# A change to a kernel

A Trainium2 kernel in raw Bass. Each change is traced through the code before it is run; then its result is given, and at the end why.

## The inputs

From the reference program:

~~~python
kernel_name = 'mk_sandwich_d1_jaxref_r4_72d827'
_drawn_inputs = setup_inputs
def setup_inputs(seed: int=0):
    np.random.seed(seed)
    _w = jnp.asarray
    def _L0_attn_setup():
        import jax, jax.numpy as jnp
        import numpy as np
        D_MODEL = 256
        NUM_HEADS = 16
        D_H = D_MODEL // NUM_HEADS
        BATCH, SEQ = (4, 512)
        key = jax.random.key(seed)
        kx, kq, kk, kv, ko = jax.random.split(key, 5)
        sigma = (2.0 / (D_MODEL + D_MODEL)) ** 0.5
        def trunc(k):
            return jax.random.truncated_normal(k, -3.0, 3.0, (D_MODEL, D_MODEL), dtype=jnp.float32) * sigma
        return {'x': jax.random.normal(kx, (BATCH, SEQ, D_MODEL), dtype=jnp.float32), 'Wq': trunc(kq), 'Wk': trunc(kk), 'Wv': trunc(kv), 'Wo': trunc(ko)}
    _L0_attn_in = _L0_attn_setup()
    def _L0_ffn_setup():
        import jax, jax.numpy as jnp
        import numpy as np
        ALPHA = 1.702
        LIMIT = 7.0
        TOP_K = 2
        key = jax.random.key(seed)
        ks = jax.random.split(key, 4)
        B, S, H, E, I = (2, 256, 256, 8, 512)
        return {'hidden_states': jax.random.normal(ks[0], (B, S, H), jnp.float32), 'router_weight': jax.random.normal(ks[1], (E, H), jnp.float32), 'router_bias': jnp.zeros((E,), jnp.float32), 'gate_up_proj': jax.random.normal(ks[2], (E, H, 2 * I), jnp.float32) * 0.02, 'gate_up_bias': jnp.zeros((E, 2 * I), jnp.float32), 'down_proj': jax.random.normal(ks[3], (E, I, H), jnp.float32) * 0.02, 'down_bias': jnp.zeros((E, H), jnp.float32)}
    _L0_ffn_in = _L0_ffn_setup()
    _d = {'L0_attn_x': _L0_attn_in['x'], 'L0_attn_Wq': _L0_attn_in['Wq'], 'L0_attn_Wk': _L0_attn_in['Wk'], 'L0_attn_Wv': _L0_attn_in['Wv'], 'L0_attn_Wo': _L0_attn_in['Wo'], 'L0_ffn_router_weight': _L0_ffn_in['router_weight'], 'L0_ffn_router_bias': _L0_ffn_in['router_bias'], 'L0_ffn_gate_up_proj': _L0_ffn_in['gate_up_proj'], 'L0_ffn_gate_up_bias': _L0_ffn_in['gate_up_bias'], 'L0_ffn_down_proj': _L0_ffn_in['down_proj'], 'L0_ffn_down_bias': _L0_ffn_in['down_bias']}
    _x0 = _d['L0_attn_x']
    _d['L0_attn_x'] = jax.random.normal(jax.random.fold_in(jax.random.key(seed), 1), (8, 1024, 256), dtype=_x0.dtype)
    del _x0
    return _d
def setup_inputs(seed=0):
    import zlib
    import numpy as np
    out = dict(_drawn_inputs(seed))
    spreads = {'L0_ffn_router_bias': (0.0, 0.486),
     'L0_ffn_gate_up_bias': (0.0, 0.1),
     'L0_ffn_down_bias': (0.0, 0.1)}
    factors = {}
    for name, (base, spread) in spreads.items():
        noise = np.random.default_rng([zlib.crc32(name.encode()), seed]).standard_normal(out[name].shape)
        drawn = base * np.exp(spread * noise) if base else spread * noise
        out[name] = jnp.asarray(drawn.astype(out[name].dtype))
    for name, factor in factors.items():
        out[name] = (out[name] * factor).astype(out[name].dtype)
    return out
~~~

## The kernel

This version passes the check below. Parts that the changes do not touch are left out, as marked.

~~~python
from contextlib import ExitStack
import concourse.bass as bass
from concourse import mybir
ALU = mybir.AluOpType
ACT = mybir.ActivationFunctionType
AX = mybir.AxisListType
F32 = mybir.dt.float32
BF16 = mybir.dt.bfloat16
I32 = mybir.dt.int32
U32 = mybir.dt.uint32
P = 128
QUAD = 32
B, S, D = 8, 1024, 256
T = B * S
H, DH = 16, 16
KT = D // P
# ... lines 17 to 20 left out
E, I = 8, 512
TOPK = 2
# ... lines 23 to 29 left out
ROW = D + 5
REGION = T + P
TILES = T * TOPK // P + E
DUMMY = E * REGION
SPARE = 12
# ... lines 35 to 48 left out
class Marks:
# ... lines 50 to 54 left out
    def wait(self, engine):
        engine.wait_ge(self.sem, self.start + self.n)
def due(starts, offset, slot):
    return [n for n, start in enumerate(starts) if start + offset == slot]
def attention_layer(nc, x, wq_t, wk_t, wv_t, wo_t, router_t, router_bias, qk_parts, v_aug, o_t, rden, x1, xs, acc, consts, ident_b, after,
                    kept, expert_weights, w_dn_in, biases_in):
    HEADS, QUADS = B * H, B * H // 4
    SETS, AHEAD = 3, 6
    MAXC = [(i, k0, min(HALF, (i + 1) * P - k0)) for i in range(SB) for k0 in range(0, (i + 1) * P, HALF)]
    EXPC = [(j, q0 := max(j * P, bank * HALF), (bank + 1) * HALF - q0)
            for bank in range(2) for j in range(SB) if j * P < (bank + 1) * HALF]
    NM, NE = len(MAXC), len(EXPC)
# ... lines 67 to 70 left out
    DIAGONAL = [c for c, (j, q0, w) in enumerate(EXPC) if q0 == j * P]
    ND = len(DIAGONAL)
    PAIRS, PER = T // 256, 4
    WIDE = 2 * P
    HEAD_SLOTS = NM // 4
    BEGIN = -AHEAD * HEAD_SLOTS
    EARLY = 4
# ... lines 78 to 97 stand in the diff
    with ExitStack() as ctx:
        def sb(name, shape, dt=F32):
            return ctx.enter_context(nc.sbuf_tensor(name, shape, dt))
        def sem(name):
            return ctx.enter_context(nc.semaphore(name))
        space, w_dn, b_dn, b_gu, gate_up_bias, down, down_bias = expert_weights
        w_qk = space[:, 0:1024].rearrange("p (k n) -> p k n", k=KT)
        w_v = space[:, 1024:1536].rearrange("p (k n) -> p k n", k=KT)
        ax = space[:, 1536:2560].rearrange("p (u c d) -> p u c d", u=2, c=2)
        xn = space[:, 2560:3072].rearrange("p (c d) -> p c d", c=2)
        xn_t = space[:, 3072:4096].rearrange("p (u k t) -> p u k t", u=2, k=KT)
# ... lines 109 to 122 left out
        blank = sb("blank", [P, 1024])
# ... lines 124 to 129 left out
        w_o = sb("w_o", [P, KT, D])
        w_r = sb("w_r", [P, KT, E])
        bias_r = sb("bias_r", [P, E])
        o_in = sb("o_in", [P, 2, KT, WIDE])
        den = sb("den", [P, 2, H * WIDE // P])
        rd_in = sb("rd_in", [P, 2, KT, WIDE])
        cx = sb("c_x", [P, 2, 2, D])
        y = sb("c_y", [P, 2, 2, D])
        x1_sb = sb("x1_sb", [P, 2, 2, D])
        h = sb("c_h", [P, 2, 2 * PER, ROW])
        h_t = sb("h_t", [P, KT, WIDE])
# ... lines 141 to 146 left out
        logits = sb("logits", [P, 2, 2 * PER, E])
        top = sb("top", [P, 2, 2 * PER, E])
        top_at = sb("top_at", [P, 2, 2 * PER, E], U32)
        diff = sb("diff", [P, 2 * PER, E])
        ex = sb("ex", [P, 2 * PER, E])
        total = sb("total", [P, 2 * PER])
        rtotal = sb("rtotal", [P, 2 * PER])
        at_f = sb("at_f", [P, 2 * PER, TOPK])
        hot = sb("hot", [P, 2 * PER, TOPK, E])
        sels = {n: sb(f"sel{n}", [P, n + 1, E], BF16) for n in (4, 2 * PER)}
        pos = sb("pos", [P, 2 * PER, E])
        prod = sb("prod", [P, 2 * PER, TOPK, E])
        slot_f = sb("slot_f", [P, 2 * PER * TOPK])
        slot_i = sb("slot_i", [P, 2, 2 * PER * TOPK], I32)
        zero_at = sb("zero_at", [P, E], I32)
        count = sb("count", [P, E])
        above = sb("above", [P, E, T // P])
# ... lines 164 to 190 left out
        o_loads = [sem(f"o_loads{u}") for u in range(2)]
        den_in, rd_out, rd_loads, cx_in = ([sem(f"{n}{u}") for u in range(2)] for n in ("den_in", "rd_out", "rd_loads", "cx_in"))
        c_den, c_on, c_w, c_raw, c_st, c_agg, c_varred, c_negated, c_rooted, c_shifted = (sem("c_" + n) for n in (
            "den", "on", "w", "raw", "st", "agg", "var", "neg", "root", "shift"))
        c_yn, c_x1, c_hn, c_tps, c_ht, c_r, c_lg, c_top, c_ix = (sem("c_" + n) for n in (
            "yn", "x1", "hn", "tps", "ht", "r", "lg", "top", "ix"))
        g_ex_in, g_ex, g_at, g_hot, g_sel, g_k, g_pos, g_base, g_total, g_rtotal, g_row, g_prod, g_slot_f, g_slots = (sem("g_" + n) for n in (
            "ex_in", "ex", "at", "hot", "sel", "k", "pos", "base", "total", "rtotal", "row", "prod", "slot_f", "slots"))
        x1_out = [sem(f"x1_out{u}") for u in range(2)]
        scattered = [sem(f"scattered{u}") for u in range(2)]
        base_set, sel_set, zero_at_ready, zeros_out, chain = (sem("g_" + n) for n in ("base_set", "sel_set", "zero_at", "zeros", "chain"))
# ... lines 202 to 205 left out
        o_v = o_t.rearrange("(b t q) (s z d) (j c) -> b j t z q s d c", b=B, t=KT, s=4, z=2, c=WIDE)[:, :, :, 0]
        den_v = o_t.rearrange("(b q) (s r) (j c n) -> b j r q s c n", b=B, s=4, j=PER, n=H * WIDE // P)[:, :, DH]
        def w_view(bank):
            return bank.rearrange("p (c d) -> p c d", c=2)
        def ring_of(g):
            b, first = GROUPS[g][0] // PER, GROUPS[g][0] % PER * 2
# ... lines 212 to 217 stand in the diff
            def load_heads(quad):
                b, s, u, row = quad // 4, quad % 4, quad % SETS, 0
                for z, often in ((0, 3), (1, 2), (2, 1)):
                    for k in range(often):
                        rows = slice(row, row + DH)
# ... lines 223 to 226 left out
                        row += DH
# ... lines 228 to 231 left out
            for j, w in enumerate((wq_t, wk_t)):
# ... lines 233 to 238 left out
            sp.dma_start(acc[0:P], blank[:, 0:D]).then_inc(acc_zero, 16)
            sp.dma_start(xs[DUMMY:DUMMY + SPARE * P].rearrange("(c p) d -> p c d", p=P),
                         blank[:, 0:ROW].unsqueeze(1).broadcast_to([P, SPARE, ROW])).then_inc(acc_zero, 16)
            for g in SLOTS:
                quad, c = divmod(g, NE)
                for a in due(A_AT, 9, g):
                    u, b, j = a % 2, a // PER, a % PER
# ... lines 246 to 252 left out
                for a in pairs_due(-1, -9, g):
                    if a + 2 < PAIRS:
                        sp.wait_ge(a_xn, a + 1)
                        sp.dma_start(ax[:, a % 2], x_v[a + 2]).then_inc(ax_in[a % 2], 16)
                if g == BEGIN:
                    for u in range(2):
                        sp.wait_ge(qk_out[u], EARLY // 2 * Q_STORES * 16)
                        sp.wait_ge(v_out[u], EARLY // 2 * 16)
                    for early in range(SETS):
# ... lines 262 to 272 stand in the diff
                        sp.wait_ge(c_on, r - 1)
                    for t in range(KT):
                        sp.dma_start(rd_in[:, u, t], rden[r, t * 8:(t + 1) * 8].unsqueeze(1).broadcast_to([8, DH, WIDE])).then_inc(rd_loads[u], 16)
                    if r >= 2:
                        sp.wait_ge(c_x1, r - 1)
                    sp.dma_start(cx[:, u], x_v[r]).then_inc(cx_in[u], 16)
                if 0 < quad and quad + 2 < QUADS and c == 0:
                    for u in range(2):
                        sp.wait_ge(qk_out[u], ((quad + 2) // 4 + 1) * PER // 2 * Q_STORES * 16)
                    sp.wait_ge(e_done, quad * NE * 4)
                    load_heads(quad + 2)
                if 0 <= quad < QUADS and c == 6:
                    sp.wait_ge(o_copied, 2 * quad + 1)
                    sp.dma_start(o_t[quad, :, 0:HALF], ot[:, 0]).then_inc(o_out[0], 16)
                if 0 < quad <= QUADS and c == 2:
                    sp.wait_ge(o_copied, 2 * quad)
                    sp.dma_start(o_t[quad - 1, :, HALF:S], ot[:, 1]).then_inc(o_out[1], 16)
                    if quad + 2 < QUADS:
                        for u in range(2):
                            sp.wait_ge(v_out[u], ((quad + 2) // 4 + 1) * PER // 2 * 16)
                        load_values(quad + 2)
# ... lines 294 to 300 stand in the diff
                        sp.wait_ge(rd_out[u], r // 2 * 16)
                    sp.dma_start(den[:, u], den_v[b, j]).then_inc(den_in[u], 16)
                    if r >= 2:
                        sp.wait_ge(c_w, r - 1)
                    for t in range(KT):
                        sp.dma_start(o_in[:, u, t], o_v[b, j, t]).then_inc(o_loads[u], 16)
                for r in due(C_AT, 9, g):
                    sp.wait_ge(c_x1, r + 1)
                    sp.dma_start(x1_v[r], x1_sb[:, r % 2]).then_inc(x1_out[r % 2], 16)
                if g == NE * 27:
                    for u in range(2):
                        sp.wait_ge(qk_out[u], PAIRS // 2 * Q_STORES * 16)
                        sp.wait_ge(v_out[u], PAIRS // 2 * 16)
                    sp.wait_ge(a_v, PAIRS)
                    for e in range(E):
                        sp.dma_start(w_dn[:, e], down[e].rearrange("(k p) n -> p k n", p=P)).then_inc(w_dn_in, 16)
# ... lines 317 to 328 stand in the diff
            sp.wait_ge(acc_zero, 10 * 16)
            sp.wait_ge(zeros_out, E * 16)
        @block.gpsimd
        def _(pool):
            pool.memset(blank[:], 0.0).then_inc(blank_set, 1)
# ... lines 334 to 342 left out
            for g in SLOTS:
                if 0 <= g < NE * QUADS and g % NE in DIAGONAL:
                    quad, c = divmod(g, NE)
# ... lines 346 to 355 left out
                if part == 2 and 1 <= head <= HEADS:
                    n = head - 1
                    slot = n % (SETS * 4)
                    pool.wait_ge(rows_sb, n + 1)
                    pool.dma_start(qs[ROWS:ROWS_M, slot], mrow[:]).then_inc(rows_in, 16)
                for a in pairs_due(-4, -14, g):
# ... lines 362 to 365 left out
                    pool.tensor_tensor(a_var[:, u], a_mv[:, u, :, 1], consts["eps"][:, 0:2], ALU.add).then_inc(a_varred, 1)
                    pool.tensor_tensor(a_minus[:, u], a_mv[:, u, :, 0], consts["minus"][:, 0:2], ALU.mult).then_inc(a_negated, 1)
                    pool.wait_ge(a_varred, a + 1)
                    pool.tensor_tensor(a_rstd[:, u], a_var[:, u], consts["power"][:, 0:2], ALU.pow).then_inc(a_rooted, 1)
# ... lines 370 to 382 stand in the diff
                            pool.wait_ge(c_yn if k == 0 else c_hn, r - 1)
                        pool.tensor_tensor(c_var[:, k, u], c_mv[:, k, u, :, 1], consts["eps"][:, 0:2], ALU.add).then_inc(c_varred, 1)
                        pool.tensor_tensor(c_minus[:, k, u], c_mv[:, k, u, :, 0], consts["minus"][:, 0:2], ALU.mult).then_inc(c_negated, 1)
                        pool.wait_ge(c_varred, n + 1)
                        pool.tensor_tensor(c_rstd[:, k, u], c_var[:, k, u], consts["power"][:, 0:2], ALU.pow).then_inc(c_rooted, 1)
# ... lines 388 to 394 stand in the diff
                    if r >= 2:
                        pool.wait_ge(x1_out[u], r // 2 * 16)
                        pool.wait_ge(c_hn, r - 1)
                    pool.tensor_tensor(x1_sb[:, u], y[:, u], cx[:, u], ALU.add).then_inc(c_x1, 1)
# ... lines 399 to 402 left out
                for i in due(S_AT, 0, g):
                    n, k = SCATTERS[i]
# ... lines 405 to 407 left out
                    pool.indirect_dma_start(out=xs, out_offset=bass.IndirectOffsetOnAxis(slot_i[:, half, first * TOPK + k:first * TOPK + k + 1], 0),
                                            in_=h[:, half, first + k // TOPK], in_offset=None).then_inc(scattered[half], 16)
        @block.vector
        def _(dve):
# ... lines 412 to 414 left out
            for e in range(E):
                last = dve.memset(base[:, e:e + 1], float(e * REGION))
            last.then_inc(base_set, 1)
            def maximum(m):
# ... lines 419 to 423 left out
                if k0 + w == (i + 1) * P:
                    if m >= RJ:
                        dve.wait_ge(s_cmax, m - RJ + 1)
                    dve.tensor_tensor_reduce(summed[:, m % RJ, 0:w], ps_s[:, m % RS, 0:w], after[:, HALF - w:HALF], 1.0, LOWEST,
                                             ALU.add, ALU.max, dst).then_inc(s_cmax, 1)
# ... lines 429 to 446 left out
            def choose(n, q):
# ... lines 448 to 450 left out
                if q == 0:
                    dve.wait_ge(c_ix, GROUPS[n][-1] + 1)
# ... lines 453 to 456 left out
                    dve.tensor_copy(at_f[:, 0:tiles], top_at[:, half, rows, 0:TOPK]).then_inc(g_at, 1)
                elif q == 1:
# ... lines 459 to 461 left out
                    for k in range(TOPK):
# ... lines 463 to 465 left out
                elif q == 2:
                    dve.wait_ge(g_hot, n + 1)
                    dve.tensor_tensor(sels[tiles][:, 0:tiles], hot[:, 0:tiles, 0], hot[:, 0:tiles, 1], ALU.add).then_inc(g_sel, 1)
            def place(n, q):
                half, first, tiles = ring_of(n)
                rows = slice(first, first + tiles)
                mine = h[:, half, rows]
                b = GROUPS[n][0] // PER
                if q == 0:
                    dve.wait_ge(g_k, n + 1)
                    if n >= 1:
                        dve.wait_ge(g_prod, n)
                    dve.tensor_tensor(pos[:, 0:tiles], ps_w[:, 0:tiles * E].rearrange("p (c e) -> p c e", e=E),
                                      base.unsqueeze(1).broadcast_to([P, tiles, E]), ALU.add).then_inc(g_pos, 1)
                    dve.wait_ge(g_pos, n + 1)
                    dve.tensor_tensor(base, base, ps_w[:, tiles * E:(tiles + 1) * E], ALU.add).then_inc(g_base, 1)
                elif q == 1:
                    for k in range(TOPK):
                        last = dve.tensor_tensor(prod[:, 0:tiles, k], hot[:, 0:tiles, k], pos[:, 0:tiles], ALU.mult)
                    last.then_inc(g_prod, 1)
                    dve.wait_ge(g_ex, n + 1)
                    dve.reduce_sum(total[:, 0:tiles], ex[:, 0:tiles], AX.X).then_inc(g_total, 1)
                elif q == 2:
                    dve.wait_ge(g_prod, n + 1)
                    dve.reduce_sum(slot_f[:, 0:tiles * TOPK], prod[:, 0:tiles].rearrange("p c k e -> p (c k) e"), AX.X).then_inc(g_slot_f, 1)
                    dve.wait_ge(g_total, n + 1)
                    dve.reciprocal(rtotal[:, 0:tiles], total[:, 0:tiles]).then_inc(g_rtotal, 1)
                elif q == 3:
                    dve.tensor_copy(mine[:, :, D + 2:D + 4], at_f[:, 0:tiles])
                    dve.tensor_scalar(mine[:, :, D + 4], consts["place"][:, first:first + tiles], float(b * S), None, ALU.add)
                    dve.wait_ge(g_rtotal, n + 1)
                    dve.tensor_tensor(mine[:, :, D:D + 2], ex[:, 0:tiles, 0:TOPK],
                                      rtotal[:, 0:tiles].unsqueeze(2).broadcast_to([P, tiles, TOPK]), ALU.mult).then_inc(g_row, 1)
                    dve.wait_ge(g_slot_f, n + 1)
                    dve.tensor_copy(slot_i[:, half, first * TOPK:(first + tiles) * TOPK], slot_f[:, 0:tiles * TOPK]).then_inc(g_slots, 1)
            for g in SLOTS:
                for s in range(4):
                    m = (g - BEGIN) * 4 + s
                    if 0 <= m < HEADS * NM + NM and m % NM == ROWS_AT and m >= NM:
                        max_rows(m // NM - 1)
# ... lines 506 to 521 stand in the diff
                            if a >= 1:
                                dve.wait_ge(a_agg, a)
                            for t in range(2):
                                last = dve.bn_stats(a_stats[:, t], ax[:, a % 2, t])
                            last.then_inc(a_st, 1)
                        for r in due(C_AT, 3, g):
# ... lines 528 to 533 left out
                        for r in due(C_AT, 9, g):
                            dve.wait_ge(c_x1, r + 1)
                            if r >= 1:
                                dve.wait_ge(c_agg, MOMENTS.index((r - 1, 1)) + 1)
                            for t in range(2):
                                last = dve.bn_stats(c_stats[:, 1, t], x1_sb[:, r % 2, t])
                            last.then_inc(c_st, 1)
                        for r in due(C_AT, 17, g):
                            half, t = r // PER % 2, r % PER * 2
# ... lines 543 to 545 left out
                            last.then_inc(c_top, 1)
                        for r in due(C_AT, 18, g):
                            half, t = r // PER % 2, r % PER * 2
                            dve.wait_ge(c_top, r + 1)
                            for c in range(t, t + 2):
# ... lines 551 to 565 stand in the diff
                            remainder(a, 1)
                        for a in pairs_due(-5, -15, g):
                            u = a % 2
                            dve.wait_ge(a_st, a + 1)
                            if a >= 2:
                                dve.wait_ge(a_shifted, a - 1)
# ... lines 572 to 579 stand in the diff
                                    dve.wait_ge(c_shifted, MOMENTS.index((r - 2, k)) + 1)
                                for t in range(2):
                                    last = dve.bn_aggr(c_mv[:, k, u, t], c_stats[:, k, t])
                                last.then_inc(c_agg, 1)
                        for r in due(C_AT, 16, g):
                            half, t = r // PER % 2, r % PER * 2
                            dve.wait_ge(c_r, r + 1)
                            dve.tensor_tensor(logits[:, half, t:t + 2], ps_w[:, 0:2 * E].rearrange("p (c e) -> p c e", e=E),
                                              bias_r[:].unsqueeze(1).broadcast_to([P, 2, E]), ALU.add).then_inc(c_lg, 1)
            dve.wait_ge(g_base, len(GROUPS))
            dve.tensor_copy(zero_at[:], base).then_inc(zero_at_ready, 1)
# ... lines 591 to 593 left out
            mark.on(dve.tensor_tensor(above[:], count[:].unsqueeze(2).broadcast_to([P, E, T // P]),
                                      consts["tile_at"][:, 0:T // P].unsqueeze(1).broadcast_to([P, E, T // P]), ALU.is_gt))
# ... lines 596 to 598 left out
            mark.on(dve.tensor_tensor(upto[:], n_tiles[:].unsqueeze(1).broadcast_to([P, E, E]),
                                      consts["not_after"].rearrange("p (e f) -> p e f", f=E), ALU.mult))
            mark.on(dve.tensor_scalar(step[:], n_tiles[:], -float(P), float(REGION), ALU.mult, ALU.add))
# ... lines 602 to 604 left out
            dve.wait_ge(pv_done, QUADS * NE)
# ... lines 606 to 608 left out
            mark.on(dve.tensor_tensor(moved, past, step[:].unsqueeze(1).broadcast_to([P, ENTRIES, E]), ALU.mult))
# ... lines 610 to 613 left out
            mark.on(dve.tensor_tensor(table[:, 0], entry[:, 0], consts["tile_at"], ALU.add))
# ... lines 615 to 617 left out
        def _(act):
            act.preload_act_table(ACT.Exp)
            act.wait_ge(v_ones, 1)
            def exponential(g, s):
                quad, c = divmod(g, NE)
# ... lines 623 to 633 left out
            def head_out(quad, k):
                act.wait_ge(pv_done, quad * NE + (FIRST if k == 0 else NE))
# ... lines 636 to 649 left out
            for g in SLOTS:
                quad, c = divmod(g, NE)
                for s in range(4):
                    if 0 <= g + 1 < NE * QUADS:
# ... lines 654 to 657 left out
                    if s == 1:
                        if 0 <= quad < QUADS and c == FIRST + 1:
                            head_out(quad, 0)
                        if 0 < quad <= QUADS and c == 1:
                            head_out(quad - 1, 1)
                    if s == 2:
                        for a in due(A_AT, 0, g):
# ... lines 665 to 668 left out
                            act.activation(xn_t[:, a % 2], bank.rearrange("p (k t) -> p k t", k=KT), ACT.Copy).then_inc(a_xt, 1)
# ... lines 670 to 696 left out
                        for r in due(C_AT, 1, g):
                            bank = ps_w[:] if r < LATE else ps_s[:, r % 2]
                            act.wait_ge(c_w, r + 1)
                            if r >= 2:
                                act.wait_ge(c_x1, r - 1)
                            act.activation(y[:, r % 2], w_view(bank), ACT.Copy).then_inc(c_raw, 1)
                        for r in due(C_AT, 6, g):
# ... lines 704 to 708 left out
                            last.then_inc(c_yn, 1)
                        for r in due(C_AT, 11, g):
                            u, b = r % 2, r // PER
                            act.wait_ge(c_shifted, MOMENTS.index((r, 1)) + 1)
                            if r % PER == 0 and b >= 2:
                                act.wait_ge(scattered[b % 2], scatters_before(b) * 16)
                            for t in range(2):
                                last = act.activation(h[:, b % 2, r % PER * 2 + t, 0:D], x1_sb[:, u, t], ACT.Identity,
                                                      bias=c_shift[:, 1, u, t:t + 1], scale=c_rstd[:, 1, u, t:t + 1])
                            last.then_inc(c_hn, 1)
                        for r in due(C_AT, 14, g):
                            bank = ps_w[:] if r < LATE else ps_e[:, r % 2]
                            act.wait_ge(c_tps, r + 1)
                            if r >= 1:
                                act.wait_ge(c_r, r)
                            act.activation(h_t[:], bank.rearrange("p (k t) -> p k t", k=KT), ACT.Copy).then_inc(c_ht, 1)
                        for n in groups_due(20, 20, g):
                            tiles = len(GROUPS[n]) * 2
                            act.wait_ge(g_ex_in, n + 1)
# ... lines 728 to 733 stand in the diff
            def bank_free():
                if used:
                    pe.wait_ge(*used[-1])
            def max_scores(m):
                head, c = divmod(m, NM)
                i, k0, w = MAXC[c]
                slot = head % (SETS * 4)
# ... lines 741 to 746 left out
                pe.matmul(ps_s[:, m % RS, 0:w], qs[0:ROWS, slot, i * P:(i + 1) * P], ks[0:ROWS, slot, k0:k0 + w],
# ... lines 748 to 752 left out
            def exp_scores(g, s):
                quad, c = divmod(g, NE)
                slot = quad % SETS * 4 + s
# ... lines 756 to 761 left out
                pe.matmul(ps_e[:, n % RE, 0:w], ks[0:ROWS_M, slot, j * P:(j + 1) * P], qs[0:ROWS_M, slot, q0:q0 + w],
                          start=True, stop=True).then_inc(e_scores, 1)
            def weigh(g):
                quad, c = divmod(g, NE)
# ... lines 766 to 776 left out
                for s in range(4):
                    last = pe.matmul(ps_o[s * QUAD:(s + 1) * QUAD, at:at + w], vs[:, u, j, s], pw[:, (g * 4 + s) % RP, 0:w],
                                     start=(j == 0), stop=(c + 1 in (FIRST, NE)))
                last.then_inc(pv_done, 1)
            def turn_over(a):
# ... lines 782 to 786 left out
                for k in range(KT):
# ... lines 788 to 790 left out
            def q_or_k(a, m, steps):
# ... lines 792 to 803 left out
                for step in steps:
                    w, k = divmod(step, KT)
                    last = pe.matmul(bank[:, w * WIDE:(w + 1) * WIDE], w_qk[:, k, (2 * m + w) * P:(2 * m + w + 1) * P], xn_t[:, u, k],
                                     start=(k == 0), stop=(k == KT - 1))
                if steps[-1] == 3:
                    last.then_inc(a_qk, 1)
            def values(a, t):
# ... lines 811 to 817 left out
                for k in range(KT):
                    last = pe.matmul(bank[:, t * D:(t + 1) * D], xn_t[:, a % 2, k, t * P:(t + 1) * P], w_v[:, k],
                                     start=(k == 0), stop=(k == KT - 1))
                if t == 1:
                    last.then_inc(a_v, 1)
            def project(r, t):
                u = r % 2
                if t == 1:
                    bank = ps_w if r < LATE else ps_s[:, u]
                elif r < LATE:
# ... lines 828 to 830 left out
                else:
                    bank = ps_s[:, u]
                    if r == LATE:
                        pe.wait_ge(s_cmax, HEADS * NM)
                    elif r >= LATE + 2:
# ... lines 836 to 838 left out
                if t == 0:
                    pe.wait_ge(c_on, r + 1)
                for k in range(KT):
                    last = pe.matmul(bank[:, t * D:(t + 1) * D], o_in[:, u, k, t * P:(t + 1) * P], w_o[:, k],
                                     start=(k == 0), stop=(k == KT - 1))
                if t == 1:
                    last.then_inc(c_w, 1)
            def turn_rows(r):
                if r < LATE:
# ... lines 848 to 850 left out
                else:
                    bank = ps_e[:, r % 2]
                    if r == LATE:
                        pe.wait_ge(e_done, NE * QUADS * 4)
                    elif r >= LATE + 2:
                        pe.wait_ge(c_ht, r - 1)
                pe.wait_ge(c_hn, r + 1)
                b, t0 = r // PER, r % PER * 2
                for k in range(KT):
# ... lines 860 to 863 left out
            def route(r, t):
# ... lines 865 to 868 left out
                for k in range(KT):
                    last = pe.matmul(ps_w[:, t * E:(t + 1) * E], h_t[:, k, t * P:(t + 1) * P], w_r[:, k],
                                     start=(k == 0), stop=(k == KT - 1))
                if t == 1:
                    last.then_inc(c_r, 1)
            def rank(n):
                tiles = len(GROUPS[n]) * 2
                sel = sels[tiles]
                bank_free()
                used.append((g_base, n + 1))
                pe.wait_ge(g_sel, n + 1)
                pe.matmul(ps_w[:, 0:(tiles + 1) * E], consts["before_b"], sel[:, 0:tiles + 1].rearrange("p c e -> p (c e)"), start=True, stop=False)
                for f in range(tiles):
                    last = pe.matmul(ps_w[:, (f + 1) * E:(tiles + 1) * E].rearrange("p (c e) -> p c e", e=E), consts["ones_b"],
                                     sel[:, f:f + 1].broadcast_to([P, tiles - f, E]), start=False, stop=(f == tiles - 1))
                last.then_inc(g_k, 1)
            for g in SLOTS:
# ... lines 886 to 890 left out
                for s in range(4):
                    m = (g - BEGIN) * 4 + s
                    if 0 <= m < HEADS * NM:
                        max_scores(m)
                    if NM <= m < HEADS * NM + NM and m % NM == ROWS_AT:
                        max_rows(m // NM - 1)
# ... lines 897 to 903 stand in the diff
                    if s == 1:
                        for a in due(A_AT, 0, g):
                            turn_over(a)
                        for a in due(A_AT, 1, g):
# ... lines 908 to 916 left out
                        for r in due(C_AT, 0, g):
                            project(r, 0)
                        for r in due(C_AT, 1, g):
                            project(r, 1)
                        for r in due(C_AT, 14, g):
# ... lines 922 to 927 stand in the diff
                        for r in due(C_AT, 15, g):
                            route(r, 0)
                if 0 < g <= NE * QUADS:
                    weigh(g - 1)
def expert_stage(nc, xs, acc, gate_up, w_dn, biases, loaded, consts, table, expert_f, load_x1):
    b_gu, b_dn = biases
    weights_in, biases_in = loaded
    with ExitStack() as ctx:
# ... lines 936 to 939 left out
        xin = sb("d_xin", [P, 2, ROW])
        w_gu = sb("w_gu", [P, 2, KT, 2 * I])
        is_it = sb("is_it", [P, 2, TOPK])
        part_of = sb("part_of", [P, 2, TOPK])
        weight = sb("weight", [P, TILES + 3])
        place = sb("place", [P, TILES + 3], I32)
        place_now = sb("place_now", [P, 2], I32)
        pad = sb("d_pad", [P, 1])
        x_t = sb("x_t", [P, 2, KT, P])
# ... lines 949 to 956 left out
        ps_x = ctx.enter_context(nc.psum_tensor("ps_x", [P, KT, P], F32))
# ... lines 958 to 968 left out
        def _(sp):
            def slots(j):
                return sp.value_load(table[0:1, 0, bass.ds(j, 1)], min_val=0, max_val=DUMMY + (SPARE - 1) * P)
            def load(j, u):
                sp.dma_start(xin[:, u], xs[bass.ds(slots(j), P), :]).then_inc(x_in[u], 16)
            def load_weights(n, u):
                e = sp.value_load(table[0:1, 1, bass.ds(n, 1)], min_val=0, max_val=E - 1)
                sp.dma_start(w_gu[:, u:u + 1], gate_up[bass.ds(e, 1)].rearrange("e (k p) n -> p e k n", p=P)).then_inc(w_in[u], 16)
# ... lines 977 to 992 left out
        def _(dve):
            def expert_of(n):
                return dve.value_load(table[0:1, 1, bass.ds(n, 1)], min_val=0, max_val=E - 1)
            def destine(n, i, u):
                dve.wait_ge(x_in[u], i * 16 + 16)
                dve.tensor_scalar(is_it[:, u], xin[:, u, D + 2:D + 4], expert_f[:, bass.ds(n, 1)], None, ALU.is_equal).then_inc(is_ready, 1)
                dve.wait_ge(is_ready, n + 1)
                dve.tensor_tensor(part_of[:, u], is_it[:, u], xin[:, u, D:D + 2], ALU.mult).then_inc(part_ready, 1)
                dve.tensor_tensor(place[:, bass.ds(n, 1)], xin[:, u, D + 4:D + 5], consts["row"], ALU.max).then_inc(taken, 1)
                dve.wait_ge(part_ready, n + 1)
                dve.reduce_sum(weight[:, bass.ds(n, 1)], part_of[:, u], AX.X).then_inc(taken, 1)
            def hidden(n, i, u):
                e = expert_of(n)
                dve.wait_ge(gu_ps, 2 * n + 1)
                for m in range(KI):
                    last = dve.tensor_scalar(gate[:, u, m], ps_g[:, u, 0, m], b_gu[:, bass.ds(e, 1), m], LIMIT, ALU.add, ALU.min)
# ... lines 1009 to 1011 left out
                for m in range(KI):
                    last = dve.tensor_scalar(up[:, m], ps_g[:, u, 1, m], b_gu[:, bass.ds(e, 1), KI + m], LIMIT + 1, ALU.add, ALU.min)
# ... lines 1014 to 1016 left out
                dve.scalar_tensor_tensor(mid[:], up[:], 1 - LIMIT, gate[:, u], ALU.max, ALU.mult).then_inc(mid_ready, 1)
                dve.wait_ge(mid_ready, n + 1)
                dve.wait_ge(sig_ready, n + 1)
                dve.tensor_tensor(act_h[:, u], mid[:], sig[:, u], ALU.mult).then_inc(act_ready, 1)
            def bias_rows(n, u):
# ... lines 1022 to 1024 left out
                dve.tensor_tensor(biased[:, u], ps_y[:, u, 0:D], b_dn[:, bass.ds(e, 1)], ALU.add).then_inc(y_biased, 1)
            dve.wait_ge(biases_in, 2 * 16)
            dve.tensor_scalar(b_gu[:, :, KI:2 * KI], b_gu[:, :, KI:2 * KI], 1.0, None, ALU.add).then_inc(one_more, 1)
# ... lines 1028 to 1036 left out
        def _(act):
# ... lines 1038 to 1048 left out
            for pairs in (range(0, T // P), range(T // P, TILES // 2)):
                with act.Fori(pairs.start, pairs.stop) as i:
                    if pairs.start == 0:
                        load_x1(act, i)
                    for u in range(2):
# ... lines 1054 to 1059 left out
                        act.activation(y[:, u], biased[:, u], ACT.Copy, scale=weight[:, bass.ds(n, 1)]).then_inc(y_ready, 1)
        @block.gpsimd
        def _(pool):
            def prepare(n, u):
                pool.wait_ge(y_ready, n + 3)
                pool.tensor_tensor(place_now[:, u:u + 1], place[:, bass.ds(n, 1)], consts["zero"].bitcast(I32), ALU.add).then_inc(place_ready, 1)
                pool.wait_ge(place_ready, n + 1)
                pool.wait_ge(carried, n + 1)
                pool.tensor_tensor(pad[:], consts["zero"], consts["zero"], ALU.add).then_inc(carried, 1)
            def add(u):
                pool.indirect_dma_start(out=acc, out_offset=bass.IndirectOffsetOnAxis(place_now[:, u:u + 1], 0),
                                        in_=y[:, u], in_offset=None, compute_op=ALU.add).then_inc(y_out, 16)
# ... lines 1072 to 1074 left out
            add(0)
# ... lines 1076 to 1078 left out
            add(1)
            with pool.Fori(1, TILES // 2) as i:
                for u in range(2):
# ... lines 1082 to 1085 left out
                    add(u)
            pool.wait_ge(y_out, TILES * 16)
        @block.tensor
        def _(pe):
            def expert_of(n):
                return pe.value_load(table[0:1, 1, bass.ds(n, 1)], min_val=0, max_val=E - 1)
            def gate_or_up(n, i, u, half, first=False):
# ... lines 1093 to 1096 left out
                for m in range(half * KI, half * KI + KI):
                    for k in range(KT):
                        last = pe.matmul(ps_g[:, u, half, m % KI], w_gu[:, u, k, m * P:(m + 1) * P], x_t[:, u, k],
                                         start=(k == 0), stop=(k == KT - 1))
                last.then_inc(gu_ps, 1)
            def turn_rows(u):
                for k in range(KT):
# ... lines 1104 to 1113 left out
            def turn(n, i, u, first=False):
# ... lines 1115 to 1121 left out
                for m in range(KI):
                    last = pe.matmul(ps_y[:, u, 0:D], act_h[:, u, m], w_dn[:, bass.ds(e, 1), m], start=(m == 0), stop=(m == KI - 1))
# ... lines 1124 to 1130 left out
def combine_stage(nc, acc, x1, x1_in, out):
    STEPS = 2 * B
    RA, RO = 6, 3
    with ExitStack() as ctx:
# ... lines 1135 to 1168 left out
        def _(pool):
            pool.wait_ge(x1_in, T // P * 16)
            for n in range(STEPS):
# ... lines 1172 to 1174 left out
                pool.tensor_tensor(res[:, n % RO], normed[:, n % 2], x1[:, n * NB:(n + 1) * NB], ALU.add).then_inc(added, 1)
# ... lines 1176 to 1182 left out
        def _(dve):
# ... lines 1184 to 1193 left out
            def normalise(n):
# ... lines 1195 to 1199 left out
                for c in range(NB):
                    last = dve.tensor_scalar(normed[:, n % 2, c], moe[:, n % RA, c], mv[:, n % 2, c, 0:1],
                                             rstd[:, n % 2, c:c + 1], ALU.subtract, ALU.mult)
# ... lines 1203 to 1208 left out
def ffn_attention_kernel(nc, x, wq_t, wk_t, wv_t, wo_t, router_t, router_bias, gate_up, gate_up_bias, down, down_bias,
# ... lines 1210 to 1212 left out
    qk_parts = scratch("qk_parts", [B, 2, 2, PARTS, P, S], BF16)
    v_aug = scratch("v_aug", [B, 4, P, SB, 4, 2 * DH])
    o_t = scratch("o_t", [B * H // 4, P, S])
    rden = scratch("rden", [T // 256, H, 256])
    x1 = scratch("x1", [T, D])
    xs = scratch("xs", [DUMMY + SPARE * P, ROW])
    acc = scratch("acc", [T + P, D])
    with ExitStack() as ctx:
# ... lines 1221 to 1238 left out
        for n, name in enumerate(("ident_b", "ones_b", "before_b")):
            consts[name] = c16[:, n * P:(n + 1) * P]
        attention_layer(nc, x, wq_t, wk_t, wv_t, wo_t, router_t, router_bias, qk_parts, v_aug, o_t, rden, x1, xs, acc, consts,
                        consts["ident_b"], c16[:, 3 * P:3 * P + HALF], (base[:], table, expert_f),
                        (space, w_dn, b_dn, b_gu, gate_up_bias, down, down_bias), weights_in, biases_in)
        x1_sb = sb("x1_all", [P, T // P, D])
        x1_v = x1.rearrange("(p n) d -> p n d", p=P)
        def load_x1(engine, n):
            engine.dma_start(x1_sb[:, bass.ds(n, 1)], x1_v[:, bass.ds(n, 1)]).then_inc(x1_in, 16)
        expert_stage(nc, xs, acc, gate_up, w_dn, (b_gu, b_dn), (weights_in, biases_in), consts, table, expert_f, load_x1)
        combine_stage(nc, acc, x1_sb, x1_in, out)
COLUMNS = (("ident", P), ("iota_e", E), ("row", 1), ("region", E), ("tile_at", ENTRIES), ("tile", ENTRIES),
           ("not_after", E * E), ("eps", NB), ("power", NB), ("minus", NB), ("place", SB), ("zero", 1))
def constants():
    import numpy as np
    index = np.arange(P)
    wide = {
        "ident": np.eye(P), "iota_e": np.arange(E), "row": index.reshape(P, 1), "region": np.arange(E) * REGION,
        "tile_at": np.arange(ENTRIES) * P, "tile": np.arange(ENTRIES),
        "not_after": (np.arange(E)[None, :] <= np.arange(E)[:, None]).reshape(-1),
        "place": index[:, None] + P * np.arange(SB)[None, :] + P, "zero": np.zeros(1),
# ... lines 1260 to 1264 left out
    after = index[None, :] > index[:, None]
# ... lines 1266 to 1292 left out
~~~

## The check

Each version is built for the chip and then run in the instruction-level simulator with its race detector on. The run must end, and the outputs must be finite and agree with the reference within bounds. A version can fail by a data race, a semaphore race, a deadlock, NaN or inf, wrong values, a read of memory that it has not written, or a refusal by the build. The simulator fills memory that was never written with NaN and refuses most reads of bytes that still belong to an earlier tile.

## Change 1, to the kernel above

~~~diff
--- before.py
+++ after.py
@@ -78,20 +78,26 @@
     A_AT = [BEGIN - 18 + 3 * a for a in range(EARLY)] + [BEGIN - 5, BEGIN + 2] + [NE * (a - 6) - 4 for a in range(6, PAIRS)]
     FIRST_EVEN = 6
     LATE = PAIRS - PER
-    C_AT = [NE * (r + 4) + 3 for r in range(LATE)] + [NE * QUADS + d for d in (4, 7, 12, 15)]
-    GROUPS = [range(PER * b, PER * b + PER) for b in range(B - 1)] + [range(LATE, LATE + 2), range(LATE + 2, PAIRS)]
+    C_AT = [NE * (r + 4) + 3 for r in range(LATE)] + [NE * QUADS + d for d in (3, 4, 21, 22)]
+    QUICK = LATE - PER
+    for r in range(QUICK, LATE):
+        C_AT[r] = C_AT[QUICK] + 6 * (r - QUICK)
+    GROUPS = [range(PER * b, PER * b + PER) for b in range(B - 2)] + [range(r, r + 2) for r in range(QUICK, PAIRS, 2)]
     G_AT = [C_AT[pairs[-1]] for pairs in GROUPS]
     SCATTERS = [(n, k) for n, pairs in enumerate(GROUPS) for k in range(len(pairs) * 2 * TOPK)]
-    STEADY = range(B - 1)
+    STEADY = range(B - 2)
     EVEN = [30 + d for turn in range(0, 4 * NE, NE) for d in (turn, turn + 6, turn + 7, turn + 9, turn + 10)]
-    S_AT = [G_AT[n] + (EVEN[k] if n in STEADY else 22 + k) for n, k in SCATTERS]
+    S_AT = [G_AT[n] + (30 + k if n == B - 3 else EVEN[k] if n in STEADY else 27 + k) for n, k in SCATTERS]
     SLOTS = range(A_AT[0] - 6, max(S_AT) + 2)
     MOMENTS = [(r, k) for slot, k, r in sorted((C_AT[r] + 3 + 6 * k, k, r) for r in range(PAIRS) for k in range(2))]
     def groups_due(steady, late, slot):
         return [n for n, start in enumerate(G_AT) if start + (steady if n in STEADY else late) == slot]
+    def rows_due(steady, quick, late, slot):
+        return [r for r, start in enumerate(C_AT) if start + (steady if r < QUICK else quick if r < LATE + 2 else late) == slot]
     def pairs_due(early, steady, slot):
         return [n for n, start in enumerate(A_AT) if start + (early if n < FIRST_EVEN else steady) == slot]
     LOADS = 12
+    NEVER = -SLOTS.stop
     Q_STORES = 4
     base, table, expert_f = kept
     iota_e = consts["iota_e"]
@@ -212,6 +218,13 @@
             return b % 2, first, len(GROUPS[g]) * 2
         def scatters_before(b):
             return sum(2 * PER * TOPK for e in range(b % 2, b, 2))
+        def clear_ends(engine, experts):
+            engine.wait_ge(zero_at_ready, 1)
+            for u in range(2):
+                engine.wait_ge(scattered[u], (T // P) * TOPK // 2 * 16)
+            for e in experts:
+                row = engine.value_load(zero_at[0:1, e:e + 1], min_val=0, max_val=E * REGION - P)
+                engine.dma_start(xs[bass.ds(row, P), :], blank[:, 0:ROW]).then_inc(zeros_out, 16)
         block = ctx.enter_context(nc.Block())
         @block.sync
         def _(sp):
@@ -262,11 +275,11 @@
                         load_heads(early)
                     for early in range(SETS):
                         load_values(early)
-                for r in due(C_AT, -6, g):
+                for r in rows_due(-6, -6, -15, g):
                     u, b, j = r % 2, r // PER, r % PER
                     sp.wait_ge(c_den, r + 1)
                     sp.dma_start(rden[r].rearrange("h (c t) -> (h c) t", c=P // H), den[:, u]).then_inc(rd_out[u], 16)
-                for r in due(C_AT, -5, g):
+                for r in rows_due(-5, -4, -12, g):
                     u = r % 2
                     sp.wait_ge(rd_out[u], (r // 2 + 1) * 16)
                     if r >= 2:
@@ -294,7 +307,7 @@
                 if 2 <= quad < 10 and c == 10:
                     sp.dma_start(acc_v[:, (quad - 2) * 2:(quad - 1) * 2],
                                  blank[:, 0:1024].unsqueeze(1).broadcast_to([P, 2, 1024])).then_inc(acc_zero, 16)
-                for r in due(C_AT, -8, g):
+                for r in rows_due(-8, -8, -17, g):
                     u, b, j = r % 2, r // PER, r % PER
                     sp.wait_ge(o_out[j // 2], (4 * b + 4) * 16)
                     if r >= 2:
@@ -317,12 +330,7 @@
                     sp.dma_start(b_gu.rearrange("p e m -> p (e m)"), gate_up_bias).then_inc(biases_in, 16)
                     sp.dma_start(b_dn.rearrange("p e d -> p (e d)"),
                                  down_bias.rearrange("(a e) d -> a (e d)", a=1).broadcast_to([P, E * D])).then_inc(biases_in, 16)
-            sp.wait_ge(zero_at_ready, 1)
-            for u in range(2):
-                sp.wait_ge(scattered[u], (T // P) * TOPK // 2 * 16)
-            for e in range(E):
-                row = sp.value_load(zero_at[0:1, e:e + 1], min_val=0, max_val=E * REGION - P)
-                sp.dma_start(xs[bass.ds(row, P), :], blank[:, 0:ROW]).then_inc(zeros_out, 16)
+            clear_ends(sp, range(0, E // 2))
             for u in range(2):
                 sp.wait_ge(x1_out[u], PAIRS // 2 * 16)
                 sp.wait_ge(o_out[u], QUADS * 16)
@@ -370,13 +378,13 @@
                     pool.wait_ge(a_negated, a + 1)
                     pool.wait_ge(a_rooted, a + 1)
                     pool.tensor_tensor(a_shift[:, u], a_minus[:, u], a_rstd[:, u], ALU.mult).then_inc(a_shifted, 1)
-                for r in due(C_AT, -3, g):
+                for r in due(C_AT[0:QUICK], -3, g):
                     u = r % 2
                     pool.wait_ge(o_loads[u], (r // 2 + 1) * KT * 16)
                     pool.wait_ge(rd_loads[u], (r // 2 + 1) * KT * 16)
                     pool.tensor_tensor(o_in[:, u], o_in[:, u], rd_in[:, u], ALU.mult).then_inc(c_on, 1)
-                for k, offset in enumerate((5, 10)):
-                    for r in due(C_AT, offset, g):
+                for k, offsets in enumerate(((5, 4, 4), (10, 10, 10))):
+                    for r in rows_due(*offsets, g):
                         u, n = r % 2, MOMENTS.index((r, k))
                         pool.wait_ge(c_agg, n + 1)
                         if r >= 2:
@@ -388,7 +396,7 @@
                         pool.wait_ge(c_negated, n + 1)
                         pool.wait_ge(c_rooted, n + 1)
                         pool.tensor_tensor(c_shift[:, k, u], c_minus[:, k, u], c_rstd[:, k, u], ALU.mult).then_inc(c_shifted, 1)
-                for r in due(C_AT, 7, g):
+                for r in due(C_AT[0:QUICK], 7, g):
                     u = r % 2
                     pool.wait_ge(c_yn, r + 1)
                     pool.wait_ge(cx_in[u], (r // 2 + 1) * 16)
@@ -506,16 +514,30 @@
                     if 0 <= m < HEADS * NM:
                         maximum(m)
                     if s == 0:
-                        for r in due(C_AT, -6, g):
+                        for r in rows_due(-6, -6, -15, g):
                             u = r % 2
                             dve.wait_ge(den_in[u], (r // 2 + 1) * 16)
                             dve.reciprocal(den[:, u], den[:, u]).then_inc(c_den, 1)
+                        for r in rows_due(NEVER, -2, -4, g):
+                            u = r % 2
+                            dve.wait_ge(o_loads[u], (r // 2 + 1) * KT * 16)
+                            dve.wait_ge(rd_loads[u], (r // 2 + 1) * KT * 16)
+                            dve.wait_ge(c_on, r)
+                            dve.tensor_tensor(o_in[:, u], o_in[:, u], rd_in[:, u], ALU.mult).then_inc(c_on, 1)
+                        for r in rows_due(NEVER, 7, 7, g):
+                            u = r % 2
+                            dve.wait_ge(c_yn, r + 1)
+                            dve.wait_ge(cx_in[u], (r // 2 + 1) * 16)
+                            dve.wait_ge(x1_out[u], r // 2 * 16)
+                            dve.wait_ge(c_hn, r - 1)
+                            dve.wait_ge(c_x1, r)
+                            dve.tensor_tensor(x1_sb[:, u], y[:, u], cx[:, u], ALU.add).then_inc(c_x1, 1)
                         for n in groups_due(19, 19, g):
                             choose(n, 0)
                     if s == 1:
-                        for n in groups_due(22, 19, g):
+                        for n in groups_due(22, 20, g):
                             choose(n, 1)
-                        for n in groups_due(27, 21, g):
+                        for n in groups_due(27, NEVER, g):
                             place(n, 0)
                         for a in pairs_due(-6, -16, g):
                             dve.wait_ge(ax_in[a % 2], (a // 2 + 1) * 16)
@@ -551,15 +573,17 @@
                                 last = dve.max_index(top_at[:, half, c], top[:, half, c], logits[:, half, c])
                             last.then_inc(c_ix, 1)
                     if s == 2:
-                        for n in groups_due(25, 19, g):
+                        for n in groups_due(25, 21, g):
                             choose(n, 2)
-                        for n in groups_due(27, 21, g):
+                        for n in groups_due(27, 24, g):
                             place(n, 1)
-                        for n in groups_due(28, 21, g):
+                        for n in groups_due(28, 25, g):
                             place(n, 2)
-                        for n in groups_due(29, 21, g):
+                        for n in groups_due(29, 26, g):
                             place(n, 3)
                     if s == 3:
+                        for n in groups_due(NEVER, 23, g):
+                            place(n, 0)
                         for a in due(A_AT, 2, g):
                             remainder(a, 0)
                         for a in due(A_AT, 4, g):
@@ -572,8 +596,8 @@
                             for t in range(2):
                                 last = dve.bn_aggr(a_mv[:, u, t], a_stats[:, t])
                             last.then_inc(a_agg, 1)
-                        for k, offset in enumerate((4, 9)):
-                            for r in due(C_AT, offset, g):
+                        for k, offsets in enumerate(((4, 3, 3), (9, 9, 9))):
+                            for r in rows_due(*offsets, g):
                                 u, n = r % 2, MOMENTS.index((r, k))
                                 dve.wait_ge(c_st, n + 1)
                                 if r >= 2:
@@ -728,6 +752,7 @@
                             if n >= 1:
                                 act.wait_ge(g_row, n)
                             act.activation(ex[:, 0:tiles], diff[:, 0:tiles], ACT.Exp).then_inc(g_ex, 1)
+            clear_ends(act, range(E // 2, E))
         @block.tensor
         def _(pe):
             used = []
@@ -897,7 +922,7 @@
                     if 0 <= g + 1 < NE * QUADS:
                         exp_scores(g + 1, s)
                     if s == 0:
-                        for n in groups_due(27, 20, g):
+                        for n in groups_due(27, NEVER, g):
                             rank(n)
                         for a in due(A_AT, 4, g):
                             q_or_k(a, 1, (1,))
@@ -922,6 +947,8 @@
                             turn_rows(r)
                         for r in due(C_AT, 16, g):
                             route(r, 1)
+                        for n in groups_due(NEVER, 23, g):
+                            rank(n)
                     if s == 2:
                         for a in due(A_AT, 3, g):
                             q_or_k(a, 1, (0,))
~~~

### Trace

**Step 1, the hunks in order.**
- Schedule: C_AT gets new late offsets and a QUICK spacing; GROUPS, STEADY and S_AT change; `rows_due` and `NEVER = -SLOTS.stop` are new.
- `clear_ends(engine, experts)`: touches zero_at, scattered, xs, zeros_out.
- sync: rden store, rd_in/cx loads and den/o_in loads move to `rows_due` offsets; the closing loop over E becomes the first half of the experts.
- gpsimd: the o_in multiply and x1 add keep only rows below QUICK; moments of k=0 come one slot sooner for later rows.
- vector: reciprocal moved; o_in multiply (c_on) and x1 add (c_x1) are added for rows from QUICK; choose and place get new offsets, with place(n, 0) moved from s == 1 to s == 3 for late groups; bn_aggr moved.
- scalar: `clear_ends(act, range(E // 2, E))` at the end.
- tensor: rank moved from s == 0 to the end of s == 1 for late groups (bank ps_w, semaphores g_sel, g_k, g_base).

**Step 2, the constants.** T = 8192, so PAIRS = 32 and QUADS = 8*16/4 = 32. HALF is defined in a line left out, but `o_t[quad, :, 0:HALF]` followed by `HALF:S`, and EXPC's two banks of HALF, make it 512. SB = 1024/128 = 8 in the same way. MAXC has one chunk for i = 0..3 and two for i = 4..7, so NM = 12. EXPC has 4 entries for bank 0 and 8 for bank 1, so NE = 12. Then HEAD_SLOTS = 3, BEGIN = -18 and A_AT[0] = -36.
LATE = 28 and QUICK = 24. C_AT[23] = 12*27 + 3 = 327. C_AT[24..27] = 339, 345, 351, 357. C_AT[28..31] = 387, 388, 405, 406.

**Step 3, groups.** Groups 0..5 hold four pairs each, and groups 6..9 hold (24,25), (26,27), (28,29), (30,31). G_AT = 87, 135, ..., 327, then 345, 357, 388, 406. STEADY is 0..5. Scatters: group 5 at 357..372, group 6 at 372..379, group 7 at 384..391, group 8 at 415..422, group 9 at 433..440. The largest is 440, so SLOTS = range(-36 - 6, 442) = range(-42, 442), and NEVER = -442.

**Step 4, does NEVER really never match?** A helper matches when `start + offset == slot`. An offset of -442 gives start - 442, which must lie below -42 to be unreachable, so start must be below 400.
- `rows_due(NEVER, -2, -4, g)` and `rows_due(NEVER, 7, 7, g)` use it for r < 24, where the largest start is 327: slot -115, outside. These are safe.
- `groups_due(NEVER, 23, g)` uses it for groups 0..5, again at most 327. Safe.
- `groups_due(27, NEVER, g)` uses it for groups 6..9: 345 gives -97, 357 gives -85, 388 gives -54, and 406 gives -36. The last lies inside range(-42, 442).

So group 9 is due at g = -36, the seventh slot of the run, once in the vector block and once in the tensor block.

**Step 5, the tensor engine at g = -36.** The code under s == 0 is `for n in groups_due(27, NEVER, g): rank(n)`, under no printed condition on g. The call is rank(9): tiles = 4, `sel = sels[4]`, `bank_free()`, then `used.append((g_base, 10))` and `pe.wait_ge(g_sel, n + 1)`, a wait for 10. g_sel rises only at `choose(n, 2)` on vector, once per call. For late groups choose(n, 2) falls at G_AT + 21, and for steady ones at +25, so the first is at g = 112. None has been issued before g = -36, so g_sel is 0.

To reach 10, vector must get through choose for all ten groups. Group 0's choice waits for `c_ix`, which follows c_top, c_lg and c_r; c_r is incremented by `route` on tensor at C_AT + 15 and + 16, after the blocked wait in the tensor program. The tensor queue therefore waits for an increment that depends on its own later matmuls.

**Step 6, the vector engine at g = -36.** Under s == 1, place(9, 0) runs `dve.wait_ge(g_k, n + 1)`, for 10. g_k is incremented only by rank. That closes the second half: tensor waits for g_sel from vector, and vector waits for g_k from tensor. Tensor's wait alone stops the kernel, as `turn_over` for pair 0 is due at A_AT[0] = -36 under s == 1, behind rank(9). No attention matmul of the main chain has run.

**Step 7, could unseen lines prevent it?** The lines left out before the tensor slot loop's `for s in range(4)` (886 to 890) could not normally skip g = -36, because `turn_over(0)` needs that same slot. On vector the s loop stands directly under `for g in SLOTS`. No bank or initial value helps: semaphores start below 10 and no other printed line increments g_sel or g_k.

**Step 8, the offset's origin.** Is the fault a miscount of the last slot? S_AT for group 9 is 406 + 27 + k, with k up to 2*2*2 - 1 = 7, hence 440. The loop adds 2. Were the stop any value up to 448, 406 - stop would still be at least -42. The count confirms the collision.

**Step 9, the other places, briefly.**
- The vector multiply of o_in is in place, with `dve.wait_ge(c_on, r)` ordering its increment after gpsimd's. For r = 24, gpsimd's 24 increments come first. The operands are fp32 in SBUF and legal.
- The x1 add waits for c_yn, cx_in, x1_out, c_hn and c_x1, the same set as gpsimd's with the count added. x1_out's `r // 2 * 16` covers the earlier store from that ring slot.
- clear_ends splits eight experts as 0..3 on sync and 4..7 on scalar. Sync still waits for `zeros_out` at E * 16, so both halves are counted. The two halves write separate expert regions, and the count waits for all of them. The Trainium skill's DMA page says a queue gives no completion order, and here the full total is awaited.
- Rank at +23 on tensor s == 1 follows choose(n, 2) at +21. Vector's place(n, 0) at +23 under s == 3 follows it, and place(n, 1) comes at +24. Group 8's rank at 411 and group 9's at 429 stand apart.

**Step 10, weighing.** Nothing else examined fails ahead of the collision at g = -36. It does not depend on timing: the wait for g_sel at 10 stands in tensor's program order before every matmul that could lead to it. The forecast is that the engines stop almost at once and the run ends as a deadlock.

Verdict before the run: it deadlocks (chance of passing: 2 in 100).

### Result

The version deadlocked.

~~~text
DeadlockException: Deadlock detected!
simulate(): machine quiescent with 24 timeline(s) still parked — deadlock:
  Core 0: PE waits for DVE, DVE waits for PE.
  The program has branches, so an instruction said to be still to come may never run.
  Core 0: PE is stuck at I-15803 (
~~~

## Trying a fix

Steps 4 to 6 found this fault: PE waiting for DVE is `rank(9)` on g_sel, and DVE waiting for PE is `place(9, 0)` on g_k, since 406 - 442 = -36 is a slot. `NEVER = -SLOTS.stop` causes both; the message is cut after I-15803.

~~~diff
--- before.py
+++ after.py
@@ -98,5 +98,5 @@
         return [n for n, start in enumerate(A_AT) if start + (early if n < FIRST_EVEN else steady) == slot]
     LOADS = 12
-    NEVER = -SLOTS.stop
+    NEVER = SLOTS.stop
     Q_STORES = 4
     base, table, expert_f = kept
~~~

Every C_AT and G_AT start is positive, so start + 442 lies beyond the last slot 441, and all four uses of NEVER become unreachable. The early stop hid the new late schedule. Rows 28 and 29 load at 379 and 380, after the store at 378; rows 30 and 31 load at 388 and 389, after the store at 386. Bank turns at 353 to 373 also order. Left-out waits remain the main risk. Chance of passing: 84 in 100.

The patched version passed the check.

The run confirms that moving the sentinel cures the deadlock, and that nothing hidden behind it fails this check; the patched version was not run on a chip. The patch adds no wait and gives up no part of the change. The forecast says "all four uses of NEVER", but the printed lines hold six: four on vector and two on tensor. No run tested one hunk alone.

## Why change 1 failed

In a schedule helper that compares `start + offset` with the slot, an integer offset does not mean "never" by itself. The sum must miss the slot range for every start that can take that offset, and this range begins below zero. Before the change every offset named a real slot, so no sentinel was needed.

The rule comes from the code's own arithmetic. The Trainium skill's page on debugging hangs lists an unsatisfiable set of semaphore waits as a cause of a hang, so a chip would hang too (not run).

The trace in hindsight. Steps 3 to 6 decided it, and their counts hold. Step 8's bound also holds, as 406 - 448 = -42. One detail of step 5 is false: `route` increments c_r only under `if t == 1`, so only at C_AT + 16, and `route(r, 0)` at C_AT + 15 increments nothing. The increment still stands behind the blocked wait, so the conclusion holds.

Step 7 rested partly on left-out lines before tensor's inner loop, arguing from `turn_over` at the same slot; the deadlock bears out that they do not skip it. The patched version, which differs from the failing one only in NEVER, settles the doubts of step 9 for the check: the vector multiply and add, the split `clear_ends` and the late rank order all passed together in the simulator. On a chip they are not run.

To carry over. When a schedule matches by `start + offset == slot` and a sentinel offset stands for "never", add the sentinel to every start that can take it, the smallest and the largest included, and compare each sum with both ends of a slot range that begins below zero.
